# A change to a kernel

A Trainium2 kernel in raw Bass. Each change is traced through the code before it is run; then its result is given, and at the end why.

## The kernel

This version passes the check below. Parts that the changes do not touch are left out, as marked.

~~~python
from contextlib import ExitStack
import numpy as np
import concourse.bass as bass
from concourse import mybir
ALU = mybir.AluOpType
ACT = mybir.ActivationFunctionType
AX = mybir.AxisListType
F32 = mybir.dt.float32
F32R = mybir.dt.float32r
BF16 = mybir.dt.bfloat16
P = 128
BANK = 512
HEAD = 64
# ... lines 14 to 23 left out
def constants(tokens):
    cos, sin = rotary_tables(tokens)
    row, col = np.arange(P)[:, None], np.arange(P)[None, :]
# ... lines 27 to 33 left out
def block_kernel(nc, x_in, Wq, bq, Wk, bk, Wv, bv, Wo, bo, gate, w1, w2, w3, c, wmod,
                 cos, sin, ident_in, causal_in, out):
    T, E = x_in.shape[1], x_in.shape[2]
    GROUPS = Wk.shape[1] // HEAD
    QH = Wq.shape[1] // HEAD // GROUPS
    PAIRS = QH // 2
    TILES = T // P
    QK = (QH + 1) * HEAD
    QKV = QK + HEAD
    NX, INNER = w1.shape[0], w1.shape[2]
    IT = INNER // P
    TB = BANK // P
    SCORE_BANKS, RING_BANKS = 2, 4
    CHUNKS = TILES // TB
# ... lines 48 to 50 left out
    N_J = CHUNKS * PAIRS
    def weight(x):
        if x[0] in ("s", "max"):
            _, J, m, t, b = x if x[0] == "max" else (x[0], x[1], x[4], x[3], x[2])
            part = 1.0 if b < J % N_J // PAIRS else ((t + 1) if x[0] == "max" else (TB - t)) / TB
# ... lines 56 to 70 left out
    def tail_steps(J):
        steps = [("sum", J, m, piece) for m in range(2) for piece in range(3)]
        steps += [("rowsum", J), ("norm", J)]
        return steps + ([("out", J // PAIRS)] if J % PAIRS == PAIRS - 1 else [])
    def diag_steps(J):
        if J // PAIRS == CHUNKS - 1:
            return [("diagsum", J, m, part) for m in range(2) for part in range(2)]
        return [("poolsum", J, m, J // PAIRS) for m in range(2)]
    main = []
    starts, pending = [], []
    for J in PAIR_STEPS:
        starts.append(len(main))
        for q in range(J // PAIRS + 1):
            for r in range(TB):
# ... lines 85 to 90 left out
                pending = [("pv", J, q, r)]
    starts.append(len(main))
    before = np.cumsum([0.0] + [weight(x) for x in main])
    begin = [float(before[k]) for k in starts]
    begin.append(begin[-1] + 30.0)
    def place(items, lo, hi):
        at = [begin[int(x)] + (x % 1) * (begin[int(x) + 1] - begin[int(x)]) for x in (lo, hi)]
        ends = np.cumsum([weight(x) for x in items])
        return [(at[0] + (at[1] - at[0]) * float(end - weight(x) / 2) / float(ends[-1]), x)
                for x, end in zip(items, ends)]
    def merge(*placed):
        return [x for _, x in sorted((y for items in placed for y in items), key=lambda y: y[0])]
    end = N_J
    side = [
        place(maxima(2, 0), 0.05, 0.99),
        place([("qmax", 2, 0)] + maxima(2, 1), 1.01, 1.74),
        place(parts(2), 0.6, 2.59), place(turned(2), 2.59, 3.05), place(parts(3), 3.23, 4.08),
# ... lines 108 to 126 stand in the diff
        i = TILES + k
        lead_in += [("proj", i)] * (k < 2 * TB) + [("low", i - 1)] * (0 < k <= 2 * TB) + [("qk", i - 2)] * (k > 1)
        if k % 2 and k // 2 in range(1, 4):
            lead_in.append(("modulation", k // 2 - 1))
        if k > TB + 1:
# ... lines 132 to 137 stand in the diff
            self.at = {}
            number = {}
            for x in order:
                self.at[x] = number.setdefault(x[0], 0)
                number[x[0]] += 1
            self.number = number
            self.slot_at, self.engine_of = {}, []
            for x in order:
                for key, engine in {
                    "proj": [(x, "dve")], "qk": [(("q",) + x[1:], "act"), (("k",) + x[1:], "act")],
                    "max": [(x, "dve")], "qmax": [(x, "act")], "rowsum": [(x, "dve")],
                    "out": [(x, "dve")],
                }.get(x[0], []):
# ... lines 151 to 174 stand in the diff
        def sem(name):
            return ctx.enter_context(nc.semaphore(name))
        PS = ctx.enter_context(nc.psum_tensor("PS", [P, 8, BANK], F32))
        SCORES, RING, AV = 0, 2, 6
        ident = sb("ident", [P, P])
        ident16 = sb("ident16", [P, P], BF16)
# ... lines 181 to 189 stand in the diff
        modcol = sb("modcol", [P, 4])
        gates = sb("gates", [P, 2, E])
        XA = sb("XA", [P, TILES, E])
        hT = sb("hT", [P, TILES, P])
# ... lines 194 to 201 left out
        k_split = sb("k_split", [P, TB, 2, P], F32R)
        q_max = sb("q_max", [P, 2, TB, QH, P], F32R)
# ... lines 204 to 211 stand in the diff
        inv_rows = sb("inv_rows", [P, BANK])
        attnT = sb("attnT", [P, PAIRS, BANK])
        full = sb("full", [P, QUADS, TB, BANK])
        diag = sb("diag", [P, 2, TB, BANK])
        X = full[:, 0].rearrange("p a b -> p (a b)").rearrange("p (i e) -> p i e", e=E)
        normed = [full[:, n].rearrange("p a b -> p (a b)").rearrange("p (i e) -> p i e", e=E)
                  for n in (3, 0)]
        wmod_sb = full[:, 1].rearrange("p a b -> p (a b)")[:, 0:6 * E]
        causal = full[:, 2, 0, 0:2 * P].rearrange("p (a b) -> p a b", b=P)
        silu_c, bo_sb, gate_bo = (full[:, 2, 1, n * P:(n + 1) * P] for n in range(3))
# ... lines 222 to 229 left out
        hT_hi, hT_lo = KT[:, 0, :], KT[:, 1, :]
# ... lines 231 to 234 left out
        logits, rank, tok_w = (full[:, 5, 3, n * TILES * NX:(n + 1) * TILES * NX]
# ... lines 236 to 243 left out
        var_ready, std_ready, norm_ready = sem("var_ready"), sem("std_ready"), sem("norm_ready")
        norm_transposed, hT_ready = sem("norm_transposed"), sem("hT_ready")
        q_scaled, masks_ready, modcol_ready = sem("q_scaled"), sem("masks_ready"), sem("modcol_ready")
        proj_added, pool_chain, rotated_ready, pool_added = (
            sem("proj_added"), sem("pool_chain"), sem("rotated_ready"), sem("pool_added"))
        ring_filled, ring_act, ring_dve, vector_chain = (
            sem("ring_filled"), sem("ring_act"), sem("ring_dve"), sem("vector_chain"))
        max_ready, scores_ready, probs_ready, pv_done = (
# ... lines 252 to 259 stand in the diff
        w2_ready, w13_ready = sem("w2_ready"), sem("w13_ready")
        hT_rounded, hT_split, w_rounded = sem("hT_rounded"), sem("hT_split"), sem("w_rounded")
        gu_filled, silu_ready, hidden_ready = sem("gu_filled"), sem("silu_ready"), sem("hidden_ready")
        y_filled, y_added = sem("y_filled"), sem("y_added")
# ... lines 264 to 285 stand in the diff
        UNITS = CHUNKS * IT
        @block.sync
        def _(sp):
            sp.dma_start(X[:], x_in[0].rearrange("(i p) e -> p i e", p=P)).then_inc(ld_x, 16)
            sp.dma_start(wmod_sb[:], wmod).then_inc(ld_mod, 16)
            sp.dma_start(c_sb[:], c.rearrange("a e -> e a")).then_inc(ld_mod, 16)
# ... lines 292 to 298 stand in the diff
                sp.dma_start(w1_sb[:, b, :], w1[bass.ds(e, 1)].rearrange("o h i -> h (o i)")).then_inc(ld_w[b], 16)
# ... lines 300 to 318 stand in the diff
                e0 = turn * 2
                for b in range(2):
                    sp.wait_ge(y_filled, (e0 + b + 1) * CHUNKS)
                    load_expert(e0 + 2 + b, b)
            for ch in range(CHUNKS):
                sp.wait_ge(y_added, (NX - 1) * TILES + (ch + 1) * TB)
                sp.dma_start(out[0].rearrange("(i p) e -> p i e", p=P)[:, ch * TB:(ch + 1) * TB],
                             XA[:, ch * TB:(ch + 1) * TB]).then_inc(stored, 16)
            sp.wait_ge(stored, CHUNKS * 16)
        @block.gpsimd
        def _(pool):
            chain = [0]
            def link(ins):
# ... lines 332 to 358 stand in the diff
                            pool.wait_ge(pv_done, n.at["pv", J, q, TB - 1] + 1)
                            a, b = quad_of[J, m, q] % QUADS, quad_of[J, m, q - 1] % QUADS
                            nc.gpsimd.tensor_tensor(full[:, a], full[:, a], full[:, b], ALU.add)\
                              .then_inc(pool_added, 1)
                            continue
                        pool.wait_ge(probs_ready, n.at["s", J, ch, TB - 1, m] + 1)
                        acc = full[:, acc_quad(J, m)]
                        if ch:
                            pool.wait_ge(pv_done, n.at["pv", J, ch - 1, TB - 1] + 1)
                            for r in range(TB):
                                last = nc.gpsimd.tensor_tensor(acc[:, r, r * P:BANK], acc[:, r, r * P:BANK],
                                                               diag[:, m, r, r * P:BANK], ALU.add)
                        else:
                            for r in range(0, TB, 2):
# ... lines 373 to 381 stand in the diff
                    pool.wait_ge(low_ready, n.at[x] - 1)
                    pool.wait_ge(q_max_ready, n.at[x] - 1)
                qk = qkv_sb[:, i % 2, :].rearrange("p (h n) -> p h n", n=HEAD)
                rc = rot_cos[:].rearrange("p (h n) -> p h n", n=HEAD)
                rs = rot_sin[:].rearrange("p (h n) -> p h n", n=HEAD)
                ro = rotated[:, i % 2].rearrange("p (h n) -> p h n", n=HEAD)
                halves = 2 * (QH + 1)
                link(nc.gpsimd.tensor_tensor(rot_cos[:].rearrange("p (h n) -> p h n", n=HALF),
                                             qkv_sb[:, i % 2, :].rearrange("p (h n) -> p h n", n=HALF),
                                             cos_sb[:, i:i + 1, :].broadcast_to([P, halves, HALF]), ALU.mult))
                for lo, hi in ((0, HALF), (HALF, HEAD)):
                    sn = sin_sb[:, i:i + 1, lo:hi].broadcast_to([P, QH + 1, HALF])
                    done = link(nc.gpsimd.tensor_tensor(rs[:, :, lo:hi], qk[:, :, HALF - lo:HEAD - lo], sn, ALU.mult))
                pool.wait_ge(pool_chain, done)
                done = link(nc.gpsimd.tensor_tensor(ro, rc, rs, ALU.add))
# ... lines 397 to 405 stand in the diff
            def split_w(b, e):
                for parts, w in ((w1_parts, w1_sb), (w3_parts, w3_sb)):
# ... lines 408 to 433 left out
        def _(act):
            for w, b, at in ((Wq, bq, slice(0, QH * HEAD)), (Wk, bk, slice(QH * HEAD, QK)), (Wv, bv, slice(QK, QKV))):
                act.dma_start(wqkv[:, 0:GROUPS, at], w.rearrange("e (g n) -> e g n", g=GROUPS)).then_inc(ld_attn, 16)
                act.dma_start(bqkv[:, 0:GROUPS, at], b.rearrange("(g n) -> g n", g=GROUPS).partition_broadcast(P))\
                   .then_inc(ld_attn, 16)
            act.dma_start(cos_sb[:], cos.rearrange("(i p) d -> p i d", p=P)).then_inc(ld_attn, 16)
# ... lines 440 to 448 stand in the diff
                    act.wait_ge(modcol_ready, 1)
                for r in chunks:
                    act.wait_ge(norm_transposed, k * CHUNKS + r + 1)
                    nc.scalar.activation(hT[:, r * TB:(r + 1) * TB, :].rearrange("p a b -> p (a b)"), PS[:, r, :],
                                         ACT.Identity, bias=modcol[:, 2 * k:2 * k + 1],
                                         scale=modcol[:, 2 * k + 1:2 * k + 2]).then_inc(hT_ready, 1)
                    if k == 1:
                        nc.scalar.activation(hT_hi[:, r * BANK:(r + 1) * BANK], PS[:, r, :],
# ... lines 457 to 480 stand in the diff
                                act.wait_ge(pool_added, n.at["poolsum", oJ, om, oq + 1] + 1)
                            else:
                                act.wait_ge(quad_added, n.at["quadsum", oJ, om, TB - 1] // TB + 1)
                    act.wait_ge(scores_ready, n.at[x] + 1)
# ... lines 485 to 499 stand in the diff
                    act.wait_ge(ring_filled, n.slot_at["k", x[1] - TB] + 1)
                q = rotated[:, b % 2, 0:QH * HEAD].rearrange("p (h n) -> p h n", n=HEAD)
                k = rotated[:, b % 2, QH * HEAD:QK].unsqueeze(1).broadcast_to([P, 2, HEAD])
# ... lines 503 to 529 stand in the diff
            nc.scalar.activation(tok_w[:], logits[:], ACT.Exp).then_inc(exp_logits, 1)
            with act.Fori(0, NX // 2) as turn:
                e0 = turn * 2
                for u in range(2 * UNITS):
                    act.wait_ge(gu_filled, e0 * UNITS + u + 1)
                    nc.scalar.activation(silu_g[:, u % 2, :], PS[:, 2 * (u % 2), :], ACT.Silu).then_inc(silu_ready, 1)
        @block.vector
        def _(dve):
            chain = [0]
            def link(ins):
                chain[0] += 1
                ins.then_inc(dve_chain, 1)
                dve.wait_ge(dve_chain, chain[0])
            def tile_stats(source, tiles):
                for i in tiles:
                    last = nc.vector.bn_stats(stats[:, i, :], source[:, i, :])
                link(last)
# ... lines 547 to 560 stand in the diff
                    last.then_inc(norm_ready, 1)
            def modulation(part):
                if part == 0:
# ... lines 564 to 572 left out
                    nc.vector.memset(PS[:, AV + 1, :], 0.0)
                    link(nc.vector.tensor_tensor(gate_bo[:], gates[:, 0, :], bo_sb[:], ALU.mult))
# ... lines 575 to 581 stand in the diff
            dve.wait_ge(ld_x, 16)
            tile_stats(X, range(TILES))
# ... lines 584 to 597 left out
            vlinks = [0]
            def vlink(ins):
# ... lines 600 to 606 stand in the diff
                kind = x[0]
# ... lines 608 to 623 stand in the diff
                    dve.wait_ge(parts_ready, n.at[x] + 1)
                    nc.vector.tensor_tensor(q_split[:, b, :, 1, :],
# ... lines 626 to 629 left out
                elif kind == "max":
                    _, J, m, t, b = x
                    ch = J % N_J // PAIRS
                    bank = ring_wait(x)
                    width = BANK if b < ch else (t + 1) * P
# ... lines 635 to 647 left out
                elif kind == "quadsum":
                    _, J, m, k = x
                    q = CHUNKS - 2
                    if k == 0:
                        dve.wait_ge(pv_done, n.at["pv", J, q, TB - 1] + 1)
                        dve.wait_ge(pool_added, n.at["poolsum", J, m, q - 1] + 1)
                    a, b = quad_of[J, m, q] % QUADS, quad_of[J, m, q - 1] % QUADS
                    last = nc.vector.tensor_tensor(full[:, a, k], full[:, a, k], full[:, b, k], ALU.add)
                    if k == TB - 1:
# ... lines 657 to 663 stand in the diff
                        dve.wait_ge(quad_added, n.at["quadsum", J, m, TB - 1] // TB + 1)
                    for r in ((0, 3), (1, 2))[part]:
                        last = nc.vector.tensor_tensor(acc[:, r, r * P:BANK], acc[:, r, r * P:BANK],
                                                       diag[:, m, r, r * P:BANK], ALU.add)
                    if part == 1:
# ... lines 669 to 677 stand in the diff
                            dve.wait_ge(diag_added, n.at["diagsum", J, m, 1] // 2 + 1)
                    if ch == 0:
                        if piece == 2:
                            nc.vector.tensor_tensor(acc[:, 0, 2 * P:BANK], acc[:, 0, 2 * P:BANK],
                                                    acc[:, 1, 2 * P:BANK], ALU.add).then_inc(sum_ready, 1)
                    elif piece < 2:
                        ins = nc.vector.tensor_tensor(acc[:, piece], acc[:, piece], acc[:, piece + 2], ALU.add)
# ... lines 685 to 688 left out
                elif kind == "rowsum":
                    J = x[1]
                    bank = ring_wait(x)
                    nc.vector.transpose(sum_cols[:], PS[:, bank, :]).then_inc(ring_dve, 1)
                    dve.wait_ge(ring_dve, n.emptied(x)[1])
                    vlink(nc.vector.reciprocal(inv_cols[:], sum_cols[:, 0:BANK:32]))
                    vlink(nc.vector.transpose(inv_rows[:].rearrange("p (a b) -> p a b", b=32),
# ... lines 696 to 703 stand in the diff
                    bank = ring_wait(x)
                    ch = x[1]
                    i = ch % CHUNKS * TB
# ... lines 707 to 730 stand in the diff
            dve.wait_ge(router_filled, 1)
            link(nc.vector.tensor_copy(logits[:], PS[:, 5, 0:TILES * NX].rearrange("p (t x) -> p t x", x=NX)))
            for j in range(NX):
                of_j = logits[:, :, j:j + 1]
                nc.vector.tensor_tensor(beats[:, :, 0:j + 1, j], of_j.broadcast_to([P, TILES, j + 1]),
                                        logits[:, :, 0:j + 1], ALU.is_gt)
                if j + 1 < NX:
# ... lines 738 to 779 left out
            turn_of(NX - 2, True)
        @block.tensor
# ... lines 782 to 797 stand in the diff
                    pe.wait_ge(norm_ready, k * CHUNKS + r + 1)
                    for t in range(TB):
                        last = nc.tensor.transpose(PS[:, r, t * P:(t + 1) * P], normed[k][:, r * TB + t, :], ident[:])
                    last.then_inc(norm_transposed, 1)
            norm(0)
            pe.wait_ge(hT_ready, CHUNKS)
            pe.wait_ge(masks_ready, 1)
            known = {}
            def need(s, value):
# ... lines 807 to 813 stand in the diff
                        engine = n.engine_of[k - RING_BANKS]
                        need(ring_sem[engine], n.engine_of[:k - RING_BANKS + 1].count(engine))
                    return RING + k % RING_BANKS
                def taken(key):
                    if key in n.slot_at:
                        engine, count = n.emptied(key)
                        need(ring_sem[engine], count)
# ... lines 821 to 828 stand in the diff
                    bank = ring_bank(("q", i))
                    for h in range(QH):
# ... lines 831 to 834 left out
                    bank = ring_bank(("k", i))
# ... lines 836 to 839 left out
                elif kind == "max":
# ... lines 841 to 843 left out
                    bank = ring_bank(x)
# ... lines 845 to 852 left out
                elif kind == "qmax":
# ... lines 854 to 857 left out
                    bank = ring_bank(x)
                    for t in range(TB):
                        last = nc.tensor.transpose(PS[:, bank, t * P:(t + 1) * P],
                                                   q_max[:, J // PAIRS % 2, t, 2 * (J % PAIRS) + m, :].bitcast(F32),
                                                   ident[:])
# ... lines 863 to 870 stand in the diff
                    kt = q * TB + r
                    q0 = r * P if q == ch else 0
                    bank = SCORES + k % SCORE_BANKS
# ... lines 874 to 880 left out
                                                start=False, stop=True)
# ... lines 882 to 897 stand in the diff
                    J = x[1]
                    need(sum_ready, 2 * n.at[x] + 2)
                    bank = ring_bank(x)
# ... lines 901 to 904 left out
                    last.then_inc(ring_filled, 1)
                elif kind == "out":
                    ch = x[1]
                    need(attn_ready, n.at["norm", PAIRS * ch + PAIRS - 1] + 1)
                    bank = ring_bank(x)
# ... lines 910 to 936 stand in the diff
                                                start=True, stop=True)
            last.then_inc(router_filled, 1)
            pe.wait_ge(hT_split, CHUNKS)
            def gate_up(e0, u, first=False):
# ... lines 941 to 997 left out
    for i, (shape, dtype) in enumerate(_OUTS):
# ... lines 999 to 1003 left out
~~~

## The check

Each version is built for the chip and then run in the instruction-level simulator with its race detector on. The run must end, and the outputs must be finite and agree with the reference within bounds. A version can fail by a data race, a semaphore race, a deadlock, NaN or inf, wrong values, a read of memory that it has not written, or a refusal by the build. The simulator fills memory that was never written with NaN and refuses most reads of bytes that still belong to an earlier tile.

## Change 1, to the kernel above

~~~diff
--- before.py
+++ after.py
@@ -108,19 +108,24 @@
         place(turned(3), 3.84, 4.87),
         place(max_steps(3), 2.01, 2.95), place(max_steps(4), 2.82, 3.88), place(max_steps(5), 4.02, 4.88),
         place(max_steps(6), 4.89, 5.72), place(max_steps(7), 5.77, 6.8),
+        place(diag_steps(5), 6.05, 6.1), place(tail_steps(5), 6.22, 6.84),
+        place(diag_steps(6) + tail_steps(6), 7.0, 7.48),
+        place(diag_steps(7), 8.01, 8.38),
+    ] + [place([("qmax", J, 1)], J - 0.03, J - 0.02) for J in range(2, N_J)]\
+      + [place(diag_steps(J), J + 1.02, J + 1.1) for J in range(5)]\
+      + [place(tail_steps(J), J + 1.36, J + 2.02) for J in range(5)]
+    next_group = [
         place(parts(CHUNKS), 6.19, 7.16), place(turned(CHUNKS), 7.32, 7.47), place(max_steps(end), 7.4, 7.71),
         place(parts(CHUNKS + 1), 7.42, 8.14), place(maxima(end + 1, 0) + maxima(end + 1, 1), 7.77, 7.85),
         place([("qmax", end, 1)], 7.71, 7.79),
         place(turned(CHUNKS + 1), 8.0, 8.36), place([("qmax", end + 1, m) for m in range(2)], 8.4, 8.7),
-        place(diag_steps(5), 6.05, 6.1), place(tail_steps(5), 6.22, 6.84),
-        place(diag_steps(6) + tail_steps(6), 7.0, 7.48),
-        place(tail_steps(-1), 0.02, 1.1), place(diag_steps(7), 8.01, 8.38),
-    ] + [place([("qmax", J, 1)], J - 0.03, J - 0.02) for J in range(2, N_J)]\
-      + [place(diag_steps(J), J + 1.02, J + 1.1) for J in range(5)]\
-      + [place(tail_steps(J), J + 1.36, J + 2.02) for J in range(5)]
-    closing = tail_steps(-1)
-    body = [("values",)] + merge([(float(b), x) for b, x in zip(before, main)], [(begin[end], x) for x in pending],
-                                 *side)
+    ]
+    def group_order(*more):
+        return merge([(float(b), x) for b, x in zip(before, main)], [(begin[end], x) for x in pending],
+                               *side, *more)
+    def of_group(order, g):
+        per_group = {"proj": TILES, "low": TILES, "qk": TILES, "out": CHUNKS}
+        return [x if x[0] == "modulation" else (x[0], x[1] + g * per_group.get(x[0], N_J)) + x[2:] for x in order]
     lead_in = []
     maxima_first = max_steps(end) + [("qmax", end, 1)] + max_steps(end + 1) + [("qmax", end + 1, 1)]
     for k in range(2 * TB + 2):
@@ -132,6 +137,11 @@
             n = len(maxima_first) // TB if k < 2 * TB + 1 else len(maxima_first)
             lead_in += maxima_first[:n]
             maxima_first = maxima_first[n:]
+    last_tail = place(tail_steps(-1), 0.02, 1.1)
+    steps = of_group(lead_in, -1)
+    for g in range(GROUPS):
+        steps += of_group(group_order(*([last_tail] if g else []),
+                                      *(next_group if g < GROUPS - 1 else [place(tail_steps(end - 1), 8.4, 8.9)])), g)
     class Counts:
         def __init__(self, order):
             self.order = order
@@ -151,24 +161,24 @@
                     self.slot_at[key] = len(self.engine_of)
                     self.engine_of.append(engine)
             self.vector_links = sum((x[0] == "maxed" and x[1] % N_J >= PAIRS)
-                                    + (x[0] == "sum" and x[1] not in range(PAIRS) and x[3] == 1)
+                                    + (x[0] == "sum" and x[1] % N_J not in range(PAIRS) and x[3] == 1)
                                     + 2 * (x[0] == "rowsum")
                                     for x in order)
         def emptied(self, key):
             n = self.slot_at[key]
             return self.engine_of[n], self.engine_of[:n + 1].count(self.engine_of[n])
+    def local(J):
+        return J % N_J // PAIRS
     QUADS = 7
     quad_of, quad_owner = {}, []
-    for x in body:
+    for x in steps:
         if x[0] == "s" and x[3] == 0:
             _, J, q, _, m = x
-            if q < J // PAIRS or q == 0:
+            if q < local(J) or q == 0:
                 quad_of[J, m, q] = len(quad_owner)
                 quad_owner.append((J, m, q))
     def acc_quad(J, m):
-        J = J % N_J
-        return quad_of[J, m, max(J // PAIRS - 1, 0)] % QUADS
-    assert len(quad_owner) % QUADS == 0
+        return quad_of[J, m, max(local(J) - 1, 0)] % QUADS
     with ExitStack() as ctx:
         def sb(name, shape, dt=F32):
             return ctx.enter_context(nc.sbuf_tensor(name, shape, dt))
@@ -181,9 +191,9 @@
         causal16 = sb("causal16", [P, 2, P], BF16)
         cos_sb = sb("cos_sb", [P, TILES, HALF])
         sin_sb = sb("sin_sb", [P, TILES, HEAD])
-        wqkv = sb("wqkv", [P, GROUPS + 1, QKV])
-        bqkv = sb("bqkv", [P, GROUPS + 1, QKV])
-        wo_sb = sb("wo_sb", [P, 1 + GROUPS, PAIRS, E])
+        wqkv = sb("wqkv", [P, GROUPS, QKV])
+        bqkv = sb("bqkv", [P, GROUPS, QKV])
+        wo_sb = sb("wo_sb", [P, GROUPS, PAIRS, E])
         c_sb = sb("c_sb", [P, 1])
         ones = sb("ones", [P, HEAD])
         gate_sb = sb("gate_sb", [P, NX])
@@ -204,8 +214,10 @@
         QT = sb("QT", [P, 2, QH, BANK], F32R)
         QMT = sb("QMT", [P, QH, BANK], F32R)
         KT = sb("KT", [P, 2, T], F32R)
-        V = sb("V", [P, TILES, HEAD])
-        V_next = sb("V_next", [P, 2 * TB, HEAD])
+        V = sb("V", [P, TILES + 2 * TB, HEAD])
+        def values(i):
+            g, t = divmod(i, TILES)
+            return t + TILES if t < 2 * TB and g % 2 else t
         part_max = sb("part_max", [P, TB, CHUNKS])
         sum_cols = sb("sum_cols", [P, BANK])
         inv_cols = sb("inv_cols", [P, BANK // 32])
@@ -252,8 +264,7 @@
             sem("max_ready"), sem("scores_ready"), sem("probs_ready"), sem("pv_done"))
         diag_added, sum_ready, attn_ready = sem("diag_added"), sem("sum_ready"), sem("attn_ready")
         quad_added = sem("quad_added")
-        engine_through, group_go, pads_ready, values_ready = (
-            sem("engine_through"), sem("group_go"), sem("pads_ready"), sem("values_ready"))
+        pads_ready = sem("pads_ready")
         parts_ready, low_ready, q_max_ready = sem("parts_ready"), sem("low_ready"), sem("q_max_ready")
         router_filled, logits_ready, exp_logits = sem("router_filled"), sem("logits_ready"), sem("exp_logits")
         ld_w = [sem("ld_w0"), sem("ld_w1")]
@@ -264,22 +275,8 @@
         stored = sem("stored")
         block = ctx.enter_context(nc.Block())
         POOL_OPS = 4
-        def loop_sems(n):
-            k = n.number
-            return [
-                (proj_added, k.get("proj", 0)), (pool_chain, POOL_OPS * k.get("proj", 0)),
-                (rotated_ready, k.get("proj", 0)), (pool_added, k.get("poolsum", 0)),
-                (diag_added, k.get("diagsum", 0) // 2),
-                (quad_added, k.get("quadsum", 0) // TB),
-                (ring_filled, len(n.engine_of)), (ring_act, n.engine_of.count("act")),
-                (ring_dve, n.engine_of.count("dve")), (vector_chain, n.vector_links),
-                (max_ready, k.get("maxed", 0)), (scores_ready, k.get("s", 0)), (probs_ready, k.get("s", 0)),
-                (pv_done, k.get("pv", 0)), (sum_ready, k.get("sum", 0) // 3),
-                (attn_ready, k.get("norm", 0)), (values_ready, k.get("values", 0)),
-                (parts_ready, k.get("low", 0)), (low_ready, k.get("low", 0)), (q_max_ready, k.get("low", 0)),
-            ]
         ring_sem = {"act": ring_act, "dve": ring_dve}
-        lead, loop, last_out = Counts(lead_in), Counts(body), Counts(closing)
+        n = Counts(steps)
         NORM_PASSES = [(0, range(CHUNKS)), (1, range(CHUNKS - 1)), (1, range(CHUNKS - 1, CHUNKS))]
         def tiles_of(chunks):
             return slice(chunks[0] * TB, (chunks[-1] + 1) * TB)
@@ -292,7 +289,7 @@
             sp.dma_start(ident[:], ident_in).then_inc(ld_const, 16)
             sp.dma_start(causal[:], causal_in).then_inc(ld_const, 16)
             sp.dma_start(bo_sb[:], bo.partition_broadcast(P)).then_inc(ld_const, 16)
-            sp.dma_start(wo_sb[:, 1:1 + GROUPS], Wo.rearrange("(g j p) e -> p g j e", p=P, j=PAIRS))\
+            sp.dma_start(wo_sb[:], Wo.rearrange("(g j p) e -> p g j e", p=P, j=PAIRS))\
               .then_inc(ld_const, 16)
             sp.dma_start(gate_sb[:], gate).then_inc(ld_const, 16)
             def load_expert(e, b):
@@ -300,19 +297,8 @@
                 sp.dma_start(w3_sb[:, b, :], w3[bass.ds(e, 1)].rearrange("o h i -> h (o i)")).then_inc(ld_w[b], 16)
                 sp.dma_start(w2_sb[:, b, :, :], w2[bass.ds(e, 1)].rearrange("o (t p) h -> p (o t) h", p=P))\
                   .then_inc(ld_w[b], 16)
-            def end_walk(n):
-                for s, count in loop_sems(n):
-                    if count:
-                        sp.wait_ge(s, count)
-                sp.wait_ge(engine_through, 4)
-                for s, count in loop_sems(n):
-                    if count:
-                        sp.sem_clear(s)
-                sp.sem_clear(engine_through)
-                sp.sem_inc(group_go, 1)
-            end_walk(lead)
-            with sp.Fori(0, GROUPS) as g:
-                end_walk(loop)
+            sp.wait_ge(pv_done, n.number["pv"])
+            sp.wait_ge(sum_ready, n.number["sum"] // 3)
             for b in range(2):
                 load_expert(b, b)
             with sp.Fori(0, NX // 2 - 1) as turn:
@@ -332,27 +318,20 @@
                 chain[0] += 1
                 ins.then_inc(pool_chain, 1)
                 return chain[0]
-            nc.gpsimd.memset(wqkv[:, GROUPS, :], 0.0)
-            nc.gpsimd.memset(bqkv[:, GROUPS, :], 0.0)
-            nc.gpsimd.memset(wo_sb[:, 0], 0.0)
-            nc.gpsimd.memset(ones[:], 1.0)
             nc.gpsimd.memset(k_split[:, :, 1, HEAD:HEAD + 1].bitcast(F32), 1.0)
             nc.gpsimd.memset(k_split[:, :, 1, HEAD + 1:P].bitcast(F32), 0.0)
             nc.gpsimd.memset(q_max[:, :, :, :, HEAD + 1:P].bitcast(F32), 0.0)
             for r in range(1, TB):
                 nc.gpsimd.memset(diag[:, :, r, 0:r * P], 0.0)
-            for m in range(2):
-                nc.gpsimd.memset(full[:, acc_quad(-1, m)], 1.0)
-            nc.gpsimd.memset(attnT[:], 0.0).then_inc(pads_ready, 1)
+            nc.gpsimd.memset(ones[:], 1.0).then_inc(pads_ready, 1)
             pool.wait_ge(ld_attn, 128)
-            def walk(n, ends):
-                chain[0] = 0
+            def walk():
                 for x in n.order:
                     if x[0] == "proj":
-                        rotary(n, x)
+                        rotary(x)
                     elif x[0] == "poolsum":
                         _, J, m, q = x
-                        ch = J // PAIRS
+                        ch = local(J)
                         if q > 1:
                             pool.wait_ge(pool_added, n.at["poolsum", J, m, q - 1] + 1)
                         if q < ch:
@@ -373,9 +352,7 @@
                                 last = nc.gpsimd.tensor_tensor(acc[:, r // 2, r * P:BANK], diag[:, m, r, r * P:BANK],
                                                                diag[:, m, r + 1, r * P:BANK], ALU.add)
                         last.then_inc(pool_added, 1)
-                pool.sem_inc(engine_through, 1)
-                pool.wait_ge(group_go, ends)
-            def rotary(n, x):
+            def rotary(x):
                 i = x[1] % TILES
                 pool.wait_ge(proj_added, n.at[x] + 1)
                 if n.at[x] >= 2:
@@ -397,9 +374,7 @@
                 assert chain[0] == POOL_OPS * (n.at[x] + 1)
                 pool.wait_ge(pool_chain, done)
                 pool.sem_inc(rotated_ready, 1)
-            walk(lead, 1)
-            with pool.Fori(0, GROUPS) as g:
-                walk(loop, g + 2)
+            walk()
             def gate_w2(b):
                 nc.gpsimd.tensor_tensor(w2_gated[:, b], w2_sb[:, b],
                                         gates[:, 1:2, :].broadcast_to([P, IT, E]), ALU.mult).then_inc(w2_ready, 1)
@@ -440,9 +415,9 @@
             act.dma_start(sin_sb[:], sin.rearrange("(i p) d -> p i d", p=P)).then_inc(ld_attn, 16)
             act.wait_ge(ld_mod, 32)
             nc.scalar.activation(silu_c[:], c_sb[:, 0:1].broadcast_to([P, P]), ACT.Silu).then_inc(silu_c_ready, 1)
-            def norm(n):
-                k, chunks = NORM_PASSES[n]
-                act.wait_ge(var_ready, n + 1)
+            def norm(part):
+                k, chunks = NORM_PASSES[part]
+                act.wait_ge(var_ready, part + 1)
                 nc.scalar.activation(rstd[:, tiles_of(chunks)], moments[:, tiles_of(chunks), 1], ACT.Sqrt)\
                   .then_inc(std_ready, 1)
                 if k == 0:
@@ -457,24 +432,22 @@
                                              ACT.Identity, bias=modcol[:, 2:3], scale=modcol[:, 3:4])\
                           .then_inc(hT_rounded, 1)
             norm(0)
-            def ring_to(n, dst, key, width, shape=None):
+            def ring_to(dst, key, width, shape=None):
                 slot = n.slot_at[key]
                 act.wait_ge(ring_filled, slot + 1)
                 src = PS[:, RING + slot % RING_BANKS, 0:width]
                 if shape:
                     src = src.rearrange("p (a b) -> p a b", a=shape)
                 nc.scalar.activation(dst, src, ACT.Copy).then_inc(ring_act, 1)
-            def exps(n, x):
+            def exps(x):
                 _, J, q, r, m = x
-                ch = J // PAIRS
+                ch = local(J)
                 bank = SCORES + n.at[x] % SCORE_BANKS
                 if q < ch:
                     k = quad_of[J, m, q]
-                    if r == 0 and k in (QUADS - 2, QUADS - 1):
-                        act.wait_ge(ring_filled, n.slot_at["rowsum", -1] + 1)
                     if r == 0 and k >= QUADS:
                         oJ, om, oq = quad_owner[k - QUADS]
-                        if oq >= oJ // PAIRS - 1:
+                        if oq >= local(oJ) - 1:
                             act.wait_ge(ring_filled, n.slot_at["rowsum", oJ] + 1)
                         else:
                             if ("poolsum", oJ, om, oq + 1) in n.at:
@@ -485,15 +458,15 @@
                     nc.scalar.activation(full[:, k % QUADS, r, :], PS[:, bank, :], ACT.Exp).then_inc(probs_ready, 1)
                 else:
                     if r == 0 and J > 0:
-                        act.wait_ge(pv_done, n.at["pv", J - 1, (J - 1) // PAIRS, TB - 1] + 1)
-                        if ("poolsum", J - 1, m, (J - 1) // PAIRS) in n.at:
-                            act.wait_ge(pool_added, n.at["poolsum", J - 1, m, (J - 1) // PAIRS] + 1)
+                        act.wait_ge(pv_done, n.at["pv", J - 1, local(J - 1), TB - 1] + 1)
+                        if ("poolsum", J - 1, m, local(J - 1)) in n.at:
+                            act.wait_ge(pool_added, n.at["poolsum", J - 1, m, local(J - 1)] + 1)
                         else:
                             act.wait_ge(diag_added, n.at["diagsum", J - 1, m, 1] // 2 + 1)
                     act.wait_ge(scores_ready, n.at[x] + 1)
                     nc.scalar.activation(diag[:, m, r, r * P:BANK], PS[:, bank, r * P:BANK], ACT.Exp)\
                       .then_inc(probs_ready, 1)
-            def round_parts(n, x):
+            def round_parts(x):
                 b, ch = x[1] % TB, x[1] // TB
                 act.wait_ge(rotated_ready, n.at[x] + 1)
                 if ("k", x[1] - TB) in n.slot_at:
@@ -503,27 +476,21 @@
                 nc.scalar.copy(q_split[:, b, :, 0, :], q)
                 nc.scalar.copy(k_split[:, b, 0, :].rearrange("p (a n) -> p a n", a=2), k).then_inc(parts_ready, 1)
                 nc.scalar.copy(q_max[:, ch % 2, b, :, 0:HEAD], q).then_inc(q_max_ready, 1)
-            def walk(n, ends):
+            def walk():
                 for x in n.order:
                     if x[0] == "low":
-                        round_parts(n, x)
+                        round_parts(x)
                     elif x[0] == "qk":
                         i = x[1] % TILES
                         ch, t = divmod(i, TB)
-                        ring_to(n, QT[:, ch % 2, :, t * P:(t + 1) * P], ("q",) + x[1:], QH * P, QH)
-                        ring_to(n, KT[:, :, i * P:(i + 1) * P], ("k",) + x[1:], 2 * P, 2)
+                        ring_to(QT[:, ch % 2, :, t * P:(t + 1) * P], ("q",) + x[1:], QH * P, QH)
+                        ring_to(KT[:, :, i * P:(i + 1) * P], ("k",) + x[1:], 2 * P, 2)
                     elif x[0] == "qmax":
-                        ring_to(n, QMT[:, 2 * (x[1] % PAIRS) + x[2], :], x, BANK)
+                        ring_to(QMT[:, 2 * (x[1] % PAIRS) + x[2], :], x, BANK)
                     elif x[0] == "s":
-                        exps(n, x)
-                    elif x[0] == "values":
-                        nc.scalar.copy(V[:, 0:2 * TB, :], V_next[:]).then_inc(values_ready, 1)
-                act.sem_inc(engine_through, 1)
-                act.wait_ge(group_go, ends)
+                        exps(x)
             act.wait_ge(pads_ready, 1)
-            walk(lead, 1)
-            with act.Fori(0, GROUPS) as g:
-                walk(loop, g + 2)
+            walk()
             norm(1)
             norm(2)
             act.wait_ge(logits_ready, 1)
@@ -547,14 +514,14 @@
                 for i in tiles:
                     last = nc.vector.bn_aggr(moments[:, i, :], stats[:, i, :])
                 link(last)
-            def norm_scale(n):
-                t = tiles_of(NORM_PASSES[n][1])
+            def norm_scale(part):
+                t = tiles_of(NORM_PASSES[part][1])
                 nc.vector.tensor_scalar(moments[:, t, 1], moments[:, t, 1], LN_EPS, None, ALU.add)\
                   .then_inc(var_ready, 1)
-                dve.wait_ge(std_ready, n + 1)
+                dve.wait_ge(std_ready, part + 1)
                 link(nc.vector.reciprocal(rstd[:, t], rstd[:, t]))
-            def normalise(source, to, n):
-                for r in NORM_PASSES[n][1]:
+            def normalise(source, to, part):
+                for r in NORM_PASSES[part][1]:
                     for i in range(r * TB, (r + 1) * TB):
                         last = nc.vector.tensor_scalar(to[:, i, :], source[:, i, :], moments[:, i, 0:1],
                                                        rstd[:, i:i + 1], ALU.subtract, ALU.mult)
@@ -575,7 +542,7 @@
                 elif part == 1:
                     nc.vector.tensor_tensor(XA[:], X[:], gate_bo[:].unsqueeze(1).broadcast_to([P, TILES, E]), ALU.add)
                 else:
-                    for g in range(1, 1 + GROUPS):
+                    for g in range(GROUPS):
                         last = nc.vector.tensor_tensor(wo_sb[:, g], wo_sb[:, g],
                                                        gates[:, 0:1, :].broadcast_to([P, PAIRS, E]), ALU.mult)
                     last.then_inc(mod_ready, 1)
@@ -600,7 +567,7 @@
                 vlinks[0] += 1
                 ins.then_inc(vector_chain, 1)
                 dve.wait_ge(vector_chain, vlinks[0])
-            def step(n, x, g):
+            def step(x):
                 def ring_wait(key):
                     dve.wait_ge(ring_filled, n.slot_at[key] + 1)
                     return RING + n.slot_at[key] % RING_BANKS
@@ -608,16 +575,14 @@
                 if kind == "modulation":
                     modulation(x[1])
                 elif kind == "proj":
-                    i = x[1]
+                    g, i = divmod(x[1], TILES)
                     bank = ring_wait(x)
                     if n.at[x] >= 2:
                         dve.wait_ge(rotated_ready, n.at[x] - 1)
                     nc.vector.tensor_tensor(qkv_sb[:, i % 2, :], PS[:, bank, 0:QK],
-                                            bqkv[:, bass.ds(g, 1), 0:QK].rearrange("p o n -> p (o n)"), ALU.add)\
+                                            bqkv[:, g, 0:QK], ALU.add)\
                       .then_inc(proj_added, 1)
-                    v = V[:, i, :] if i < TILES else V_next[:, i - TILES, :]
-                    nc.vector.tensor_tensor(v, PS[:, bank, QK:QKV],
-                                            bqkv[:, bass.ds(g, 1), QK:QKV].rearrange("p o n -> p (o n)"), ALU.add)\
+                    nc.vector.tensor_tensor(V[:, values(x[1]), :], PS[:, bank, QK:QKV], bqkv[:, g, QK:QKV], ALU.add)\
                       .then_inc(ring_dve, 1)
                 elif kind == "low":
                     b = x[1] % TB
@@ -657,7 +622,7 @@
                         last.then_inc(quad_added, 1)
                 elif kind == "diagsum":
                     _, J, m, part = x
-                    ch = J // PAIRS
+                    ch = local(J)
                     acc = full[:, acc_quad(J, m)]
                     if part == 0:
                         dve.wait_ge(probs_ready, n.at["s", J, ch, TB - 1, m] + 1)
@@ -669,9 +634,9 @@
                         last.then_inc(diag_added, 1)
                 elif kind == "sum":
                     _, J, m, piece = x
-                    ch = J // PAIRS
+                    ch = local(J)
                     acc = full[:, acc_quad(J, m)]
-                    if piece == 0 and J >= 0:
+                    if piece == 0:
                         if ("poolsum", J, m, ch) in n.at:
                             dve.wait_ge(pool_added, n.at["poolsum", J, m, ch] + 1)
                         else:
@@ -696,8 +661,7 @@
                                               inv_cols[:].unsqueeze(2).broadcast_to([P, BANK // 32, 32])))
                 elif kind == "norm":
                     J = x[1]
-                    if J >= 0:
-                        dve.wait_ge(pv_done, n.at["pv", J, J // PAIRS, TB - 1] + 1)
+                    dve.wait_ge(pv_done, n.at["pv", J, local(J), TB - 1] + 1)
                     nc.vector.tensor_tensor(attnT[:, J % PAIRS, :], PS[:, AV + J % 2, :], inv_rows[:], ALU.mult)\
                       .then_inc(attn_ready, 1)
                 elif kind == "out":
@@ -707,24 +671,14 @@
                     rows = XA[:, i:i + TB, :].rearrange("p a b -> p (a b)")
                     nc.vector.tensor_tensor(rows, rows, PS[:, bank, :], ALU.add).then_inc(ring_dve, 1)
             dve.wait_ge(pads_ready, 1)
-            def walk(n, g, ends):
-                vlinks[0] = 0
-                for x in n.order:
-                    step(n, x, g + 1 if x[0] == "proj" and x[1] >= TILES else g)
-                dve.sem_inc(engine_through, 1)
-                dve.wait_ge(group_go, ends)
-            walk(lead, -1, 1)
-            with dve.Fori(0, GROUPS) as g:
-                walk(loop, g, g + 2)
-            vlinks[0] = 0
-            for x in last_out.order:
-                if x[0] == "rowsum":
+            for x in n.order:
+                if x == ("rowsum", GROUPS * N_J - 1):
                     tile_stats(XA, range(TILES - TB))
                     norm_scale(1)
-                elif x[0] == "out":
+                elif x == ("out", GROUPS * CHUNKS - 1):
                     normalise(XA, normed[1], 1)
-                step(last_out, x, GROUPS)
-            dve.wait_ge(ring_dve, last_out.emptied(("out", -1))[1])
+                step(x)
+            dve.wait_ge(ring_dve, n.emptied(("out", GROUPS * CHUNKS - 1))[1])
             tile_stats(XA, range(TILES - TB, TILES))
             norm_scale(2)
             normalise(XA, normed[1], 2)
@@ -782,16 +736,16 @@
         def _(pe):
             pe.wait_ge(ld_mod, 32)
             pe.wait_ge(silu_c_ready, 1)
-            for n, m in enumerate((0, 1, 3, 4)):
-                last = nc.tensor.matmul(PS[:, 5, n:n + 1], wmod_sb[:, m * E:(m + 1) * E], silu_c[:, 0:1],
+            for col, m in enumerate((0, 1, 3, 4)):
+                last = nc.tensor.matmul(PS[:, 5, col:col + 1], wmod_sb[:, m * E:(m + 1) * E], silu_c[:, 0:1],
                                         start=True, stop=True)
             last.then_inc(mod_filled, 1)
             for m in range(2):
                 last = nc.tensor.matmul(PS[:, AV + m, 0:3 * E], silu_c[:], wmod_sb[:, 3 * m * E:3 * (m + 1) * E],
                                         start=True, stop=True)
             last.then_inc(mod_filled, 1)
-            def norm(n):
-                k, chunks = NORM_PASSES[n]
+            def norm(part):
+                k, chunks = NORM_PASSES[part]
                 if k == 0:
                     pe.wait_ge(ld_const, 80)
                 for r in chunks:
@@ -807,7 +761,7 @@
                 if known.get(id(s), 0) < value:
                     known[id(s)] = value
                     pe.wait_ge(s, value)
-            def step(n, x, g):
+            def step(x):
                 def ring_bank(key):
                     k = n.slot_at[key]
                     if k >= RING_BANKS:
@@ -821,8 +775,7 @@
                 kind = x[0]
                 if kind == "proj":
                     nc.tensor.matmul(PS[:, ring_bank(x), 0:QKV], hT[:, x[1] % TILES, :],
-                                     wqkv[:, bass.ds(g, 1), :].rearrange("p o n -> p (o n)"),
-                                     start=True, stop=True).then_inc(ring_filled, 1)
+                                     wqkv[:, x[1] // TILES, :], start=True, stop=True).then_inc(ring_filled, 1)
                 elif kind == "qk":
                     i = x[1]
                     need(low_ready, n.at["low", i] + 1)
@@ -863,8 +816,8 @@
                     last.then_inc(ring_filled, 1)
                 elif kind == "s":
                     _, J, q, r, m = x
-                    ch, h, k = J // PAIRS, 2 * (J % PAIRS) + m, n.at[x]
-                    taken(("k", ch * TB + TB - 1))
+                    ch, h, k = local(J), 2 * (J % PAIRS) + m, n.at[x]
+                    taken(("k", J // PAIRS * TB + TB - 1))
                     taken(("qmax", J, m))
                     if k >= SCORE_BANKS:
                         need(probs_ready, k - SCORE_BANKS + 1)
@@ -882,16 +835,16 @@
                     last.then_inc(scores_ready, 1)
                 elif kind == "pv":
                     _, J, q, r = x
-                    ch = J // PAIRS
+                    ch = local(J)
                     need(probs_ready, n.at["s", J, q, r, 1] + 1)
-                    need(values_ready, 1)
-                    if q == 0 and r == 0 and J >= 1:
+                    if q == 0 and r == 0 and J >= 2:
                         need(attn_ready, n.at["norm", J - 2] + 1)
                     kt = q * TB + r
                     q0 = r * P if q == ch else 0
                     for m in range(2):
                         pT = full[:, quad_of[J, m, q] % QUADS, r, :] if q < ch else diag[:, m, r, q0:BANK]
-                        last = nc.tensor.matmul(PS[HEAD * m:HEAD * (m + 1), AV + J % 2, q0:BANK], V[:, kt, :],
+                        last = nc.tensor.matmul(PS[HEAD * m:HEAD * (m + 1), AV + J % 2, q0:BANK],
+                                                V[:, values(J // N_J * TILES + kt), :],
                                                 pT, start=(kt == 0), stop=(kt == ch * TB + TB - 1))
                     last.then_inc(pv_done, 1)
                 elif kind == "rowsum":
@@ -910,27 +863,16 @@
                     for t in range(TB):
                         for j in range(PAIRS):
                             last = nc.tensor.matmul(PS[:, bank, t * P:(t + 1) * P], attnT[:, j, t * P:(t + 1) * P],
-                                                    wo_sb[:, bass.ds(g + (ch >= 0), 1), j, :]
-                                                    .rearrange("p o n -> p (o n)"),
+                                                    wo_sb[:, ch // CHUNKS, j, :],
                                                     start=(j == 0), stop=(j == PAIRS - 1))
                     last.then_inc(ring_filled, 1)
             pe.wait_ge(pads_ready, 1)
             pe.wait_ge(q_scaled, 1)
-            def walk(n, g, ends):
-                known.clear()
-                for x in n.order:
-                    step(n, x, g + 1 if x[0] == "proj" and x[1] >= TILES else g)
-                pe.sem_inc(engine_through, 1)
-                pe.wait_ge(group_go, ends)
-            walk(lead, -1, 1)
-            with pe.Fori(0, GROUPS) as g:
-                walk(loop, g, g + 2)
-            known.clear()
-            for x in last_out.order:
-                step(last_out, x, GROUPS)
-            for n in (1, 2):
-                norm(n)
-                for r in NORM_PASSES[n][1]:
+            for x in n.order:
+                step(x)
+            for part in (1, 2):
+                norm(part)
+                for r in NORM_PASSES[part][1]:
                     pe.wait_ge(hT_ready, CHUNKS + r + 1)
                     for i in range(r * TB, (r + 1) * TB):
                         last = nc.tensor.matmul(PS[:, 5, i * NX:(i + 1) * NX], hT[:, i, :], gate_sb[:],
~~~

### Trace

1. The hunks in order.
- Schedule: `next_group` is split from `side`; `group_order` and `of_group` number steps globally. `steps` is the lead-in, then every group, with `tail_steps(end - 1)` at 8.4 to 8.9 in the last group.
- `Counts`, `local`, `quad_of`, `acc_quad`: one global numbering, and the `QUADS` assert goes.
- Buffers: `wqkv`, `bqkv` and `wo_sb` lose their pad group. `V` gets 8 more tiles and `V_next` goes.
- Semaphores: `engine_through`, `group_go`, `values_ready`, `loop_sems` and all clears go. `n = Counts(steps)` is the only count.
- SP: `end_walk` becomes waits on `pv_done` and `sum_ready`.
- Pool: pad memsets go; one walk.
- ACT: one walk, with no `values` copy and no wait on `rowsum -1`.
- DVE: V writes go through `values`; the last rowsum and last out are recognised by global index.
- PE: static weight indices, `pv` waits on norm J-2 from J=2, one walk, then the norm and router passes.

2. Sizes. `normed` and `X` view 4*512 = 2048 columns as `TILES` tiles of 128, so TILES=16 and CHUNKS=4. The schedule names J up to 7 and `begin[8]`, so N_J=8 and PAIRS=2, QH=4. GROUPS is not printed.

3. Are the global indices right? In group g, `tail_steps(-1)` gives J = 8g-1 and out = 4g-1, the previous group's last. PE uses `wo_sb[:, ch // CHUNKS]`: out 3 takes group 0, out 7 group 1. For proj 16, `divmod(16, 16)` gives g=1, i=0. PE's `x[1] // TILES` agrees. The indices stay in range.

4. V reuse. Group 0 tile 0 is in slot 0, group 1 tile 0 in slot 16, group 2 tile 0 in slot 0 again. Tile 8 has slot 8 in every group. Can DVE overwrite slot 8 before group 0's last pv reads it? Group 1's `parts(2)` starts at 0.6 of its group, after the pending pv. DVE waits `ring_filled` for that proj, and the Trainium skill's TensorE page has matmuls start and complete in program order. Slot 0 for group 2 is written late in group 1, after group 0's pv. Ordered.

5. Quads. A group takes 4*2 + 2*4 + 2*6 = 28, a multiple of 7.
- Indices 22 to 27 belong to J=7. For J=8, m=0, k=28 is slot 0, and owner 21 is the accumulator of (6,1). Pool writes it after `probs_ready` for J=8; those scores follow rowsum 6 on PE. Ordered.
- k=29 is slot 1, whose owner (7,0,0) was read by an earlier Pool fold, before the `diag_added` that ACT awaits for J=8.
- k=30 and 31 have owners (7,1,0) and (7,0,1). The latter is read by DVE's quadsum, before the `diag_added` that ACT awaits for J=8.
- k=33 for J=10 has owner (7,0,2): `act.wait_ge(ring_filled, n.slot_at["rowsum", oJ] + 1)` covers it, and that rowsum is scheduled by 1.1, before J=10 starts at 2. No cycle there.

6. The lead-in barrier is gone. Modulation part 1 reads X in `full[:, 0]` on DVE at k=5. Pool's first quad write needs probs of J=0, which need qmax, which needs DVE maxima from k=6 on. The chain covers it. The memset of bank AV+1 in part 0 is likewise before pv J=1.

7. PE `pv` at J=0 and 1 waits on no norm. Banks 6 and 7 held gate results that DVE read in part 0, ahead of the maxima. Closed by the same chain.

8. Now the tail and the bank of the last out. Formerly `last_out` had its own numbering: rowsum slot 0 in bank 2, out slot 1 in bank 3. Now slots are global. Per group: proj 16, q and k 32, qmax 16, rowsum 8, out 4. A max exists for each of 4 values of t, each m, and b up to ch: 2*8*(1+2+3+4) = 160. The total is 236 = 4*59. The body of `maxima` is left out, but four values of t keep the count a multiple of 4. Over all groups the slot count is 0 mod 4. The last step to take a slot is the last out, so its slot is 3 mod 4, bank RING+3 = 5.

9. What else touches bank 5 at the end? The router on PE, straight after `norm(1)`: `last = nc.tensor.matmul(PS[:, 5, i * NX:(i + 1) * NX], hT[:, i, :], gate_sb[:],`. DVE's last out reads all of it: `nc.vector.tensor_tensor(rows, rows, PS[:, bank, :], ALU.add).then_inc(ring_dve, 1)`.

10. Does a wait order that read before the router write? DVE's order at the end is: stats and `norm_scale(1)` (`var_ready` 2) before rowsum; rowsum; norm; `normalise(XA, normed[1], 1)`, which raises `norm_ready` for r=0,1,2; only then `step(x)` for out. PE's order is: out matmuls into bank 5, `ring_filled`, then `norm(1)`, waiting `norm_ready` 5, 6, 7, all raised before the out add. It transposes into banks 0, 1, 2. ACT waits `var_ready` 2 and `norm_transposed`, then raises `hT_ready`. PE waits `hT_ready` CHUNKS+r+1 = 5 and writes bank 5. No link passes through the last `ring_dve` increment. Its only printed waiter is DVE itself, `dve.wait_ge(ring_dve, n.emptied(...)[1])`. PE's `ring_bank` would wait for it only at a later slot, and none follows.

11. Timing may put the add first, since the transposes and ACT work take time, but that is no order. The Trainium skill's PSUM page says a TensorE write and a VectorE read in one bank and quadrant must be guarded by a semaphore, and the chip does not arbitrate. Here even columns 0 to 12*NX overlap, so both bytes and bank conflict.

12. Other tail banks: bank 2 holds slot N-4. The last slots are qmax (7,1), rowsum 6, rowsum 7, out, so bank 2 is the qmax copy that PE's scores await through `taken`. Bank 3 (rowsum 6) is rewritten in `norm(2)` after later DVE work. `normed[1]` in `full[:, 0]` overwrites slot 0 after rowsum 6. These are ordered; only bank 5 is open.

13. SP loads experts after all pv and sums. The lines for the expert buffers are left out, so no finding there. No deadlock or wrong index was found. The forecast is a data race on PSUM bank 5, between DVE's last out add and PE's first router matmuls; it is missing on every schedule, because the last out always lands in bank 5.

Verdict before the run: it fails with a data race (chance of passing: 7 in 100).

### Result

The version failed with a data race.

~~~text
PsumBankConflict: PSUM bank conflict (core 0): PE WRITE(PS) and the earlier DVE READ(PS) both use PSUM bank 5, partitions 0-31, and nothing orders them: the earlier instruction is DVE instruction #1482 and engine PE is only synchronized with DVE instructions through #1481.
Prior Instruction I-6395 : DVE TensorTensor wait:S[ring_filled]>=944 out=[dt.float32@XA_set+1536:[[2048, 128], [1, 512]]] in=[dt.float32@XA_set+1536:[[2048, 128], [1, 512]], dt.float32@PS_set+2560:[[4096, 128], [1, 512]]] op=AluOpType.add  update:S[ring_dve]++1
Current Instruction I-12718 :  PE Matmult wait:S[hT_ready]>=5 out=[dt.float32@PS_set+2560:[[4096, 128], [1, 8]]] in=[dt.float32@gate_sb_set:[[8, 128], [1, 8]], dt.float32@hT_set:[[2048, 128], [1, 128]]] start_tensor_calc=True stop_tensor_calc=True tile_size=(128, 128) tile_position=(0, 0) 
~~~

## Trying a fix

Step 10 found it. The message matches: DVE instruction #1482 is the last out's add (`ring_filled` >= 944), PE's router matmul waits only `hT_ready` >= 5, and PE is synchronized through #1481. PE must wait for that add's `ring_dve` count before writing bank 5.

~~~diff
--- before.py
+++ after.py
@@ -873,4 +873,5 @@
             for part in (1, 2):
                 norm(part)
+                need(ring_dve, n.emptied(("out", GROUPS * CHUNKS - 1))[1])
                 for r in NORM_PASSES[part][1]:
                     pe.wait_ge(hT_ready, CHUNKS + r + 1)
~~~

`ring_dve` is raised by the add itself, and the count is the one that DVE already waits for, so every router write follows the read. No cycle arises: the add waits for `ring_filled`, which PE raises before `norm(1)`, DVE's waits ahead of it need nothing that PE does behind the new wait, and the transposes stay ahead of the wait. Bank 3 is rewritten only after later DVE work. The remaining risk is a second race behind this one, chiefly in the expert loads, whose buffers are left out. Chance of passing: 83 in 100.

The patched version passed the check.

The run confirms that no race remains in the simulator; the patched version was not run on a chip. The wait cures the fault, and `known` drops its second call. In the forecast, "the transposes stay ahead of the wait" holds for `norm(1)` only, since those of `norm(2)` follow it. The patch gives up the overlap of the first router matmuls with the add. Moving the router and the logits copy to bank 4 might keep it; the PE and DVE lines on the banks that the experts use are left out.

## Why change 1 failed

The rule is on the Trainium skill's PSUM page: TensorE and VectorE on one bank and quadrant need a semaphore, and the hardware raises an error instead of stalling. Before the change `last_out` had its own count, which put the out in bank 3. That bank was next rewritten in `norm(2)`, whose `norm_ready` follows the DVE wait on `ring_dve`. By that page, accesses that meet on a chip end the run with status 1004, and the colliding read can return wrong data.

The trace in hindsight. The forecast was right. Steps 8 to 10 decided it: 236 slots per group, the last out in bank 5, and no link from the out add to PE's router matmul. The message agrees with the count, which rested on the left-out bodies of `maxima` and `max_steps`: 944 = 4 × 236, which with 236 slots per group makes GROUPS 4. Whatever the split, the last slot is 943, and its bank is 5. The `[1, 8]` output gives NX = 8, so the overlap of step 11 is 12 × 8 = 96 columns.

Step 12's list of the last slots also rests on left-out lines. The patched version speaks for the closures on V, the quads and the lead-in in the simulator only.

To carry over. When loops with their own slot counts are merged into one global count, recompute which PSUM bank the last ring slots take, and check that every fixed-bank use after the walk is ordered after that slot's reader, by a wait of its own or through a chain of waits.
